# A change to a kernel

A Trainium2 kernel in Tile. Each change is traced through the code before it is run; then its result is given, and at the end why.

## The reference

~~~python
import numpy as np
import jax
import jax.numpy as jnp
def _softmax(x, axis=-1):
    return jax.nn.softmax(x, axis=axis)
def _gelu(x):
    return jax.nn.gelu(x, approximate=True)
def _silu(x):
    return jax.nn.silu(x)
def _sigmoid(x):
    return jax.nn.sigmoid(x)
def _layernorm(x, axis=-1, eps=1e-05):
    m = jnp.mean(x, axis=axis, keepdims=True)
    v = jnp.var(x, axis=axis, keepdims=True)
    return (x - m) / jnp.sqrt(v + eps)
def _scatter_add(tgt, idx, src, axis=0):
    return tgt.at[idx].add(src)
def _segment_sum(src, seg, n):
    return jax.ops.segment_sum(src, seg, n)
kernel_name = 'mk_adaln_d1_jaxref_r4_bd6188'
def setup_inputs(seed: int=0):
    np.random.seed(seed)
    _w = jnp.asarray
    def _L0_attn_setup():
        import jax, jax.numpy as jnp
        import numpy as np
        D_MODEL = 256
        N_HEADS = 16
        SEQ_LEN = 512
        BATCH = 4
        D_HEAD = D_MODEL // N_HEADS
        key = jax.random.key(seed)
        ks = jax.random.split(key, 5)
        s = 1.0 / np.sqrt(D_MODEL)
        x = jax.random.normal(ks[0], (BATCH, SEQ_LEN, D_MODEL), dtype=jnp.float32)
        W_qkv = jax.random.uniform(ks[1], (3 * D_MODEL, D_MODEL), jnp.float32, -s, s)
        b_qkv = jax.random.uniform(ks[2], (3 * D_MODEL,), jnp.float32, -s, s)
        W_o = jax.random.uniform(ks[3], (D_MODEL, D_MODEL), jnp.float32, -s, s)
        b_o = jax.random.uniform(ks[4], (D_MODEL,), jnp.float32, -s, s)
        return {'x': x, 'W_qkv': W_qkv, 'b_qkv': b_qkv, 'W_o': W_o, 'b_o': b_o}
    _L0_attn_in = _L0_attn_setup()
    def _L0_ffn_setup():
        import jax, jax.numpy as jnp
        import numpy as np
        D_MODEL, D_FF, N_EXPERTS, TOP_K = (256, 512, 8, 2)
        B, S = (2, 512)
        key = jax.random.key(seed)
        k1, k2, k3, k4 = jax.random.split(key, 4)
        scale = 0.02
        return {'x': jax.random.normal(k1, (B, S, D_MODEL), dtype=jnp.float32), 'gate_w': jax.random.normal(k2, (D_MODEL, N_EXPERTS), dtype=jnp.float32) * scale, 'w1': jax.random.normal(k3, (N_EXPERTS, D_MODEL, D_FF), dtype=jnp.float32) * scale, 'w2': jax.random.normal(k4, (N_EXPERTS, D_FF, D_MODEL), dtype=jnp.float32) * scale}
    _L0_ffn_in = _L0_ffn_setup()
    _L0_c = _w((lambda *s: np.random.randn(*s).astype(np.float32) * 0.05)(4, 256))
    _L0_wmod = _w((lambda *s: np.random.randn(*s).astype(np.float32) * 0.05)(256, 6 * 256) * 256 ** (-0.5))
    _d = {'L0_attn_x': _L0_attn_in['x'], 'L0_attn_W_qkv': _L0_attn_in['W_qkv'], 'L0_attn_b_qkv': _L0_attn_in['b_qkv'], 'L0_attn_W_o': _L0_attn_in['W_o'], 'L0_attn_b_o': _L0_attn_in['b_o'], 'L0_ffn_gate_w': _L0_ffn_in['gate_w'], 'L0_ffn_w1': _L0_ffn_in['w1'], 'L0_ffn_w2': _L0_ffn_in['w2'], 'L0_c': _L0_c, 'L0_wmod': _L0_wmod}
    _x0 = _d['L0_attn_x']
    _d['L0_attn_x'] = jax.random.normal(jax.random.fold_in(jax.random.key(seed), 1), (4, 1024, 256), dtype=_x0.dtype)
    del _x0
    return _d
def reference(L0_attn_x, L0_attn_W_qkv, L0_attn_b_qkv, L0_attn_W_o, L0_attn_b_o, L0_ffn_gate_w, L0_ffn_w1, L0_ffn_w2, L0_c, L0_wmod):
    def _L0_attn_ref(x, W_qkv, b_qkv, W_o, b_o):
        import jax, jax.numpy as jnp
        import numpy as np
        D_MODEL = 256
        N_HEADS = 16
        SEQ_LEN = 512
        BATCH = 4
        D_HEAD = D_MODEL // N_HEADS
        b, t, d = x.shape
        qkv = x @ W_qkv.T + b_qkv
        qkv = qkv.reshape(b, t, 3, N_HEADS, D_HEAD)
        Q, K, V = jnp.moveaxis(qkv, 2, 0)
        Q = Q.transpose(0, 2, 1, 3)
        K = K.transpose(0, 2, 1, 3)
        V = V.transpose(0, 2, 1, 3)
        scores = jnp.einsum('bhqd,bhkd->bhqk', Q, K) / np.sqrt(D_HEAD)
        causal = jnp.triu(jnp.full((t, t), -jnp.inf, dtype=scores.dtype), k=1)
        attn = jax.nn.softmax(scores + causal, axis=-1)
        O = jnp.einsum('bhqk,bhkd->bhqd', attn, V)
        O = O.transpose(0, 2, 1, 3).reshape(b, t, d)
        return O @ W_o.T + b_o
    def _L0_ffn_ref(x, gate_w, w1, w2):
        import jax, jax.numpy as jnp
        import numpy as np
        D_MODEL, D_FF, N_EXPERTS, TOP_K = (256, 512, 8, 2)
        B, S = (2, 512)
        router_logits = jnp.einsum('bsd,de->bse', x, gate_w)
        top_logits, top_idx = jax.lax.top_k(router_logits, TOP_K)
        top_w = jax.nn.softmax(top_logits, axis=-1)
        combine = jnp.sum(jax.nn.one_hot(top_idx, N_EXPERTS, dtype=x.dtype) * top_w[..., None], axis=-2)
        h = jax.nn.silu(jnp.einsum('bsd,edf->ebsf', x, w1))
        y = jnp.einsum('ebsf,efd->ebsd', h, w2)
        out = jnp.einsum('ebsd,bse->bsd', y, combine)
        return out
    x = L0_attn_x
    mod = (_silu(L0_c) @ L0_wmod).reshape(L0_c.shape[0], 6, 1, -1)
    sa, ca, ga, sb, cb, gb = (mod[:, 0], mod[:, 1], mod[:, 2], mod[:, 3], mod[:, 4], mod[:, 5])
    ga = (2 * (ga >= 0) - 1) * jnp.maximum(jnp.abs(ga), 0.25)
    gb = (2 * (gb >= 0) - 1) * jnp.maximum(jnp.abs(gb), 0.25)
    h = _layernorm(x, axis=-1) * (1 + ca) + sa
    x = x + ga * _L0_attn_ref(h, L0_attn_W_qkv, L0_attn_b_qkv, L0_attn_W_o, L0_attn_b_o)
    h = _layernorm(x, axis=-1) * (1 + cb) + sb
    x = x + gb * _L0_ffn_ref(h, L0_ffn_gate_w, L0_ffn_w1, L0_ffn_w2)
    return x
_drawn_inputs = setup_inputs
def setup_inputs(seed=0):
    import zlib
    import numpy as np
    out = dict(_drawn_inputs(seed))
    spreads = {}
    factors = {'L0_attn_W_qkv': 7.467,
     'L0_attn_b_qkv': 8.0,
     'L0_attn_W_o': 5.903,
     'L0_attn_b_o': 21.513,
     'L0_ffn_gate_w': 4.912,
     'L0_ffn_w1': 4.274,
     'L0_ffn_w2': 4.233,
     'L0_c': 3.062,
     'L0_wmod': 3.011}
    for name, (base, spread) in spreads.items():
        noise = np.random.default_rng([zlib.crc32(name.encode()), seed]).standard_normal(out[name].shape)
        drawn = base * np.exp(spread * noise) if base else spread * noise
        out[name] = jnp.asarray(drawn.astype(out[name].dtype))
    for name, factor in factors.items():
        out[name] = (out[name] * factor).astype(out[name].dtype)
    return out
~~~

## The kernel

This version passes the check below. Parts that the changes do not touch are left out, as marked.

~~~python
from collections import deque
from contextlib import ExitStack
import concourse.bass as bass
import concourse.tile as tile
from concourse import mybir
from concourse.masks import make_identity
from concourse._compat import with_exitstack
F32 = mybir.dt.float32
I32 = mybir.dt.int32
BF16 = mybir.dt.bfloat16
AF = mybir.ActivationFunctionType
ALU = mybir.AluOpType
AX = mybir.AxisListType
PSUM = bass.MemoryType.PSUM
DRAM = bass.MemoryType.DRAM
P = 128
D = 256
NDC = D // P
H = 16
DH = D // H
HW = 32
NQD = H * HW // P
E = 8
FF = 512
NFC = FF // P
BLK = 256
RW = D + 3
EPS = 1e-5
MASKED = -(2.0**127)
SCALE = 1.0 / DH**0.5
def layer_norm_pieces(nc, pool, x_b, eps, tag):
# ... lines 32 to 34 left out
    def stats(t):
        st = pool.tile([P, 6], F32, tag=f"st{tag}", name=f"st{tag}")
# ... lines 37 to 60 left out
    nc.scalar.activation(out, ps, AF.Identity, bias=bias, scale=scale)
# ... lines 62 to 79 left out
):
    nc = tc.nc
    B, T, _ = x.shape
    NT = T // P
    NH = T // 512
    NTOK = B * T
# ... lines 86 to 88 left out
    NB = NFULL + NHALF
    EARLY = -(-(2 * (NTOK - T) - E * (BLK - 1)) // BLK)
    ROWS = NTOK + BLK
    JUNK = E * ROWS
    const = ctx.enter_context(tc.tile_pool(name="const", bufs=1))
    xpool = ctx.enter_context(tc.tile_pool(name="xpool", bufs=1))
    dram = ctx.enter_context(tc.tile_pool(name="dram", bufs=1, space=DRAM))
    slots = dram.tile([JUNK + BLK, RW], F32, name="slots")
    blank = dram.tile([BLK, RW], F32, name="blank")
    mods = dram.tile([B, 4, D], F32, name="mods")
    def ctile(shape, name, dtype=F32):
        return const.tile(shape, dtype, tag=name, name=name)
# ... lines 101 to 110 left out
    for j in range(4):
        nc.gpsimd.affine_select(
            out=extra, in_=extra, compare_op=ALU.not_equal, fill=-1.0, base=-HW * j - DH,
            pattern=[[0, 1]], channel_multiplier=1,
# ... lines 115 to 117 left out
    nc.gpsimd.affine_select(
        out=cmask[:, 512 - P : 512], in_=cmask[:, 512 - P : 512], compare_op=ALU.is_ge, fill=MASKED,
        base=0, pattern=[[-1, P]], channel_multiplier=1,
    )
    qmask, unit = ctile([P, P], "qmask", BF16), ctile([P, P], "unit", BF16)
    nc.gpsimd.tensor_copy(qmask, cmask[:, 512 - P : 512])
    nc.gpsimd.tensor_copy(unit, ident)
    lower, upto = ctile([P, E, E], "lower"), ctile([P, E, E], "upto")
    for mask, op in ((lower, ALU.is_gt), (upto, ALU.is_ge)):
        nc.gpsimd.memset(mask, 1.0)
        nc.gpsimd.affine_select(
            out=mask, in_=mask, compare_op=op, fill=0.0, base=0,
            pattern=[[1, E], [-1, E]], channel_multiplier=0,
        )
    before, ones = ctile([P, P], "before"), ctile([P, P], "ones")
    nc.gpsimd.memset(ones, 1.0)
    nc.gpsimd.memset(before, 1.0)
    nc.gpsimd.affine_select(
        out=before, in_=before, compare_op=ALU.is_gt, fill=0.0, base=0,
        pattern=[[1, P]], channel_multiplier=-1,
    )
    def counted(pattern, name, base=0, channel=0):
        shape = [P, *(n for _, n in pattern)]
        i = ctile(shape, name + "_i", I32)
        nc.gpsimd.iota(i, pattern=pattern, base=base, channel_multiplier=channel)
        f = ctile(shape, name)
        nc.gpsimd.tensor_copy(f, i)
        return i, f
    token = counted([[T, B], [P, NT]], "token", 0, 1)[0]
    batch = counted([[1, B], [0, NT]], "batch")[1]
    batches = counted([[0, BLK // P], [1, B]], "batches")[1]
    ebase = counted([[ROWS, E]], "ebase")[1]
    steps = counted([[BLK, NTOK // BLK]], "steps")[1]
    sizes = EARLY, NFULL - EARLY, NHALF
    blocks = counted([[1, max(sizes)]], "blocks")[1]
    tables = [ctile([P, 2, n], f"table{i}", I32) for i, n in enumerate(sizes)]
    blank_at = ctile([P, E], "blank_at", I32)
    taken, taken2 = ctile([P, E + 1], "taken"), ctile([P, E + 1], "taken2")
    cumt = ctile([P, NT + 1, E], "cumt")
    nc.gpsimd.memset(cumt, 0.0)
    eps = ctile([P, 1], "eps")
    nc.gpsimd.memset(eps, EPS)
    top_w = ctile([P, B, 2, NT], "top_w")
    modT = ctile([P, 4, B], "modT")
# ... lines 162 to 215 stand in the diff
    def apart(inst, group, others, reason):
        for o in others:
            tc.declare_no_dep(inst, group=o, reason=reason)
        tc.add_to_no_dep_group(group, inst)
    def in_order(inst):
        tc.keep_in_program_order(inst)
    def route_pieces(b, misc):
        route = {}
        def begin():
            route["md"] = tmp("md", [P, 2, D])
            for k in range(2):
                nc.sync.dma_start(out=route["md"][:, k, :], in_=mods[b, 2 + k, :].partition_broadcast(P))
            route["ln"], route["ln_pieces"] = layer_norm_pieces(nc, rp, xs[b], eps, "b")
        def ln(*ks):
            for k in ks:
                route["ln_pieces"][k]()
        def row(t):
            if t == 0:
                route["hr"], route["lg"] = tmp("hr", [P, NT, RW]), tmp("lg", [P, NT, E])
            mv, rs = route["ln"]
            r = route["hr"][:, t, 0:D]
            in_order(nc.vector.scalar_tensor_tensor(
                r, xs[b][:, t, :], mv[:, t, 0:1], route["md"][:, 0, :], ALU.subtract, ALU.mult
            ))
            nc.vector.scalar_tensor_tensor(r, r, rs[:, t : t + 1], route["md"][:, 1, :], ALU.mult, ALU.add)
        def turned(half, dc):
            if dc == 0:
                route["h2T"] = tmp("h2T", [P, NDC, 512])
            ps = misc()
            for i in range(4):
                nc.tensor.transpose(
                    ps[:, i * P : (i + 1) * P], route["hr"][:, 4 * half + i, dc * P : (dc + 1) * P], ident
                )
            nc.scalar.copy(route["h2T"][:, dc, :], ps)
        def logits(half):
            ps = misc()
            for i in range(4):
                for dc in range(NDC):
                    nc.tensor.matmul(
                        ps[:, i * E : (i + 1) * E], route["h2T"][:, dc, i * P : (i + 1) * P], gw[:, dc, :],
# ... lines 256 to 348 left out
        ps = misc()[:, 0:E]
# ... lines 350 to 398 left out
    def early_pieces(misc):
# ... lines 400 to 406 left out
        def rest():
# ... lines 408 to 440 left out
    NJ = BLK // P
# ... lines 442 to 447 left out
        table, at = tables[grid[i][0]], grid[i][1]
# ... lines 449 to 478 left out
        for dc in range(NDC):
# ... lines 480 to 483 left out
    def hidden(xt, w, bank, hs):
        n = xt.shape[2]
        nf = 512 // n
        for fc0 in range(0, NFC, nf):
            ps = bank().rearrange("p (c n) -> p c n", n=n)
            for k in range(nf):
                fc = fc0 + k
                for dc in range(NDC):
                    nc.tensor.matmul(
                        ps[:, k, :], w[:, dc, fc * P : (fc + 1) * P], xt[:, dc, :],
                        start=(dc == 0), stop=(dc == NDC - 1),
                    )
            nc.scalar.activation(hs[:, fc0 : fc0 + nf, :], ps, AF.Silu)
        return hs
    def answered(i, xb, hs, w, gs, ps, y):
# ... lines 499 to 505 left out
        for j in range(nj):
            nc.vector.tensor_tensor(y[:, j, :], ps[:, j, :], gs[:, j, :], ALU.mult)
            added = nc.gpsimd.indirect_dma_start(
                out=out_rows, out_offset=bass.IndirectOffsetOnAxis(ap=xb[:, j, D : D + 1].bitcast(I32), axis=0),
                in_=y[:, j, :], in_offset=None, bounds_check=NTOK - 1, oob_is_err=False, compute_op=ALU.add,
            ).ins
            others = (f"block{i}", "begun last") if i < FIRST else (f"block{i}",)
            apart(added, f"block{i}", others, "a token is once at most in a block, and early ones have none of the last batch")
    FIRST = 2
    with ExitStack() as actx:
        def pool(name, bufs, **kw):
            return actx.enter_context(tc.tile_pool(name=name, bufs=bufs, **kw))
        xnp = pool("xnp", 1)
        apool = pool("apool", 1)
        ocp = pool("ocp", 3)
        nrm = pool("nrm", 2)
        wgp = pool("wgp", 1)
        small = pool("small", 3)
        htp = pool("htp", 1)
        qkc = pool("qkc", 2)
        pp = pool("pp", 10)
        mxp = pool("mxp", 3)
        dnp = actx.enter_context(tc.tile_pool(name="dnp", bufs=3, space=DRAM))
        ps_sc = pool("ps_sc", 7, space=PSUM)
        ps_av = pool("ps_av", 1, space=PSUM)
        def atile(shape, name):
            return apool.tile(shape, F32, tag=name, name=name)
        def load(ap_in, shape, name, eng=nc.sync):
# ... lines 534 to 557 stand in the diff
        qTs, kTs = [None] * 3, [None] * 3
        for i in ((NU - 3) % 3, (NU - 2) % 3):
            qTs[i], kTs[i] = atile([P, T], f"qT{i}"), atile([P, T], f"kT{i}")
# ... lines 561 to 579 stand in the diff
                for f in pieces:
                    f()
                st["hT", b] = htp.tile([P, NDC, T], F32, tag="hT", name="hT")
            def piece(half, dc):
                def run():
                    if dc == 0:
                        st["xn", b] = normalized(nc, xnp, xs[b], *st["ln", b], half, "a")
                    transposed(
                        nc, misc(), st["xn", b], dc, ident,
                        st["hT", b][:, dc, half * 512 : (half + 1) * 512],
                        scale1[:, dc, b : b + 1], modT[:, dc, b : b + 1],
                    )
                return run
            out = [piece(h, dc) for h in range(NH) for dc in range(NDC)]
            return [lambda f=out[0]: (begin(), f())] + out[1:]
        def v_pieces(b):
            def piece(t):
                def run():
                    ps = misc()
                    for dc in range(NDC):
                        nc.tensor.matmul(
                            ps[:, 0:D], st["hT", b][:, dc, t * P : (t + 1) * P], wv_s[:, dc, :],
                            start=(dc == 0), stop=(dc == NDC - 1),
                        )
                    nc.vector.tensor_tensor(
                        vaug[b % 2][:, t, :, 0:DH],
                        ps[:, 0:D].rearrange("p (h d) -> p h d", d=DH),
                        bv_s.rearrange("p (h d) -> p h d", d=DH),
                        ALU.add,
                    )
                return run
            return [piece(t) for t in range(NT)]
        def qk_pieces(b, c):
            def piece(which, part):
                def run():
                    if part == 0:
                        st[which, b, c] = qkc.tile([P, T], F32, tag=which, name=which)
                    w = wq_s if which == "qc" else wk_s
                    cols = slice(part * 256, (part + 1) * 256)
                    ps = misc()[:, 0:256]
                    for dc in range(NDC):
                        nc.tensor.matmul(
                            ps, w[:, dc, c * P : (c + 1) * P], st["hT", b][:, dc, cols],
                            start=(dc == 0), stop=(dc == NDC - 1),
                        )
                    bias, scale = (bq_s, SCALE) if which == "qc" else (bk_s, 1.0)
                    nc.scalar.activation(
                        st[which, b, c][:, cols], ps, AF.Identity, bias=bias[:, c : c + 1], scale=scale
                    )
                return run
            return [piece(w, part) for part in range(T // 256) for w in ("qc", "kc")]
        def spread(u):
            def run():
                b, qd = divmod(u, NQD)
                nc.sync.dma_start(out=qTs[u % 3][DH : P : HW, :], in_=zrows)
                for src, dst in ((st["qc", b, qd // 2], qTs[u % 3]), (st["kc", b, qd // 2], kTs[u % 3])):
                    for j in range(4):
                        r = 64 * (qd % 2) + DH * j
                        nc.sync.dma_start(out=dst[HW * j : HW * j + DH, :], in_=src[r : r + DH, :])
            return run
        m_steps = (
            [(3 - i, 0) for i in range(4)] + [(4 + i, 0) for i in range(4)] + [(7 - i, 1) for i in range(4)]
        )
        def m_step(u, i, j):
            qt, kb = m_steps[i]
            half = qt // 4
            last = kb == half
            n = (qt % 4 + 1) * P if last else 512
            ps = bank("ps_max")
            r = HW * j
            nc.tensor.matmul(
                ps[:, 0:n], qTs[u % 3][r : r + HW, qt * P : (qt + 1) * P],
                kTs[u % 3][r : r + HW, kb * 512 : kb * 512 + n], start=True, stop=True,
            )
            if not last:
                if ("mf", u) not in st:
                    st["mf", u] = mxp.tile([P, 4, 4], F32, tag="mf", name="mf")
                nc.vector.tensor_reduce(st["mf", u][:, j, qt - 4 : qt - 3], ps, AX.X, ALU.max)
                return
            if ("mx", u, half) not in st:
                st["mx", u, half] = mxp.tile([P, 4, 4], F32, tag="mx", name="mx")
            nc.vector.tensor_tensor_reduce(
                out=unused[:, 0:n], in0=ps[:, 0:n], in1=cmask[:, 512 - n : 512], scale=1.0,
                scalar=st["mf", u][:, j, qt - 4 : qt - 3] if kb else MASKED, op0=ALU.add, op1=ALU.max,
                accum_out=st["mx", u, half][:, j, qt % 4 : qt % 4 + 1],
            )
        def max_rows(u, half):
            def run():
                ps = misc()[0:16, 0:P]
                nc.tensor.transpose(ps, st["mx", u, half].rearrange("p j i -> p (j i)"), ident)
                rows = mxp.tile([16, P], F32, tag="rows", name="rows")
                nc.scalar.copy(rows, ps)
                nc.sync.dma_start(
# ... lines 673 to 678 stand in the diff
            r0 = max(0, kt - 4 * qb) * P
            n = 512 - r0
            ps = bank("ps_s")
            r = HW * j
            nc.tensor.matmul(
                ps[:, 0:n], kTs[u % 3][r : r + HW, kt * P : (kt + 1) * P],
                qTs[u % 3][r : r + HW, qb * 512 + r0 : (qb + 1) * 512], start=True, stop=kt < 4 * qb,
            )
            return ps
        def weigh(i, scores, tiled):
            qb, kt = s_steps[i]
            n = 512 - max(0, kt - 4 * qb) * P
            if kt >= 4 * qb:
                w = HW if tiled else P
                for ps in scores:
                    for k in range(0, P, w):
                        nc.tensor.matmul(ps[k : k + w, 0:P], qmask[:, k : k + w], unit, start=False, stop=True)
            return [exponential(ps, n) for ps in scores]
        def exponential(ps, n):
            pt = pp.tile([P, 512], F32, tag="pt", name="pt")
            nc.scalar.activation(pt[:, 0:n], ps[:, 0:n], AF.Exp)
            return pt
        def av_step(u, i, pts):
            b, qd = divmod(u, NQD)
            qb, kt = s_steps[i]
            r0 = max(0, kt - 4 * qb) * P
            if kt == 0:
                st["av"] = ps_av.tile([P, 512], F32, tag="av", name="av")
            av = st["av"]
            for j in range(4):
                nc.tensor.matmul(
                    av[HW * j : HW * (j + 1), r0:512], vaug[b % 2][:, kt, 4 * qd + j, :],
                    pts[j][:, 0 : 512 - r0], start=(kt == 0), stop=(kt == 4 * qb + 3),
# ... lines 712 to 717 left out
            if ("oc", b, qd // 2) not in st:
                st["oc", b, qd // 2] = ocp.tile([P, T], F32, tag="oc", name="oc")
            oc = st["oc", b, qd // 2]
# ... lines 721 to 726 left out
            def invert():
# ... lines 728 to 731 left out
                nc.sync.dma_start(
                    out=rec[at : at + 64, :], in_=inv.unsqueeze(1).to_broadcast([4, DH, 512])
                )
                st["rec", u, qb] = rec
            def divide():
                rec = st.pop(("rec", u, qb))
                nc.gpsimd.tensor_tensor(
                    oc[at : at + 64, cols], oc[at : at + 64, cols], rec[at : at + 64, :], ALU.mult
                )
            return [invert, divide]
        def gate_pieces(b):
            def load():
                st["ga"] = ga = wgp.tile([P, D], F32, tag="ga", name="ga")
                nc.sync.dma_start(out=ga, in_=mods[b, 0, :].partition_broadcast(P))
            def gate_bias():
                in_order(nc.vector.tensor_tensor(st["ga"], bo_s, st["ga"], ALU.mult))
            def add(t):
                in_order(nc.vector.tensor_tensor(xs[b][:, t, :], xs[b][:, t, :], st["ga"], ALU.add))
            def weigh():
                st["wg", b] = wgp.tile([P, 2, D], F32, tag="wg", name="wg")
                nc.gpsimd.tensor_tensor(
                    st["wg", b], wo_s, st["ga"].unsqueeze(1).to_broadcast([P, 2, D]), ALU.mult
                )
            return [load, gate_bias] + [lambda t=t: add(t) for t in range(NT)], [load, weigh]
        def wo_pieces(b):
            def piece(t):
                def run():
                    ps = misc()
                    for c in range(2):
                        nc.tensor.matmul(
                            ps[:, 0:D], st["oc", b, c][:, t * P : (t + 1) * P], st["wg", b][:, c, :],
                            start=(c == 0), stop=(c == 1),
                        )
                    nc.vector.tensor_tensor(xs[b][:, t, :], xs[b][:, t, :], ps[:, 0:D], ALU.add)
                    if t % 4 == 3:
                        at = slice(t - 3, t + 1)
                        begun = nc.sync.dma_start(out=out_view[b, :, at, :], in_=xs[b][:, at, :]).ins
                        if b < B - 1:
                            apart(begun, "begun", ("begun",), "each token is written once")
                        else:
                            others = "begun", "begun last", *(f"block{i}" for i in range(FIRST))
# ... lines 773 to 787 stand in the diff
                w = xs[1 + i].rearrange("p t d -> p (t d)")
                kc = qkc.tile([P, T], F32, tag="kc", name="kc")
                xb = kc[:, 0 : NJ * RW].rearrange("p (j d) -> p j d", d=RW)
                fetch_rows(i, xb)
                half = NDC * FF
                wa, wb = load_weights(
                    i, w[:, 0:half].rearrange("p (c f) -> p c f", f=FF),
                    w[:, half : 2 * half].rearrange("p (c d) -> p c d", d=D),
                )
                first[i].update(xb=xb, wa=wa, wb=wb)
            def prepare(i):
                if i == 0:
                    h = st["first hs"] = htp.tile([P, NDC, T], F32, tag="hT", name="hT")
                    for k in range(FIRST):
                        first[k]["hs"] = h[:, k, :].rearrange("p (c n) -> p c n", n=BLK)
                    for name in ("xt", "y"):
                        qc = qkc.tile([P, T], F32, tag="qc", name="qc")
                        for k in range(FIRST):
                            first[k][name] = qc[:, 512 * k : 512 * (k + 1)].rearrange("p (a n) -> p a n", n=BLK)
                f = first[i]
                share = mxp.tile([P, 4, 4], F32, tag="mf", name="mf")[:, 0:NJ, 0:B]
                gs = xs[0][:, B + NJ * i : B + NJ * (i + 1), :]
                f["xt"] = turned(f["xb"], misc().rearrange("p (c n) -> p c n", n=BLK), f["xt"])
                f["gs"] = gates_of(f["xb"], share, gs)
            def loads():
                for i in range(FIRST):
                    load(i)
            return [*early_pieces(misc), loads, lambda: None] + [lambda i=i: prepare(i) for i in range(FIRST)]
        def first_hidden(i):
            f = first[i]
            hidden(f["xt"], f["wa"], misc, f["hs"])
        def first_answer(i):
# ... lines 820 to 826 stand in the diff
        step = 0
# ... lines 828 to 847 stand in the diff
                for k in range(B):
# ... lines 849 to 855 stand in the diff
                    choices, last = map(deque, route_pieces(b - 1, misc))
                if (b, qd, i) == (B - 1, 1, 2):
                    sends = last
                    ends, table, rest, *loads = first_pieces()
                    for k, f in enumerate((ends, table, rest)):
                        sends[k] = lambda f=f, send=sends[k]: (send(), f())
                    sends.extend(loads)
# ... lines 863 to 882 stand in the diff
                    if todo:
                        todo.popleft()()
                if gates:
                    gates.popleft()()
                early = b == B - 1 and (qd, i) < (1, 2)
                sending = early or not choices
                for _ in range(2 - i % 2 if b == B - 1 and not early else 1):
                    if choices and not (early and len(choices) < 19):
                        choices.popleft()()
                if sends and sending:
                    sends.popleft()()
                step += 1
            while b + 1 < B and len(todo) > 1:
                todo.popleft()()
            if u + 1 < NU:
                todo.appendleft(max_rows(u + 1, 1))
        finish(pending)
# ... lines 900 to 903 left out
        invert, divide = (f for _, f in soon)
# ... lines 905 to 911 left out
    with ExitStack() as ectx:
        def pool(name, bufs, **kw):
            return ectx.enter_context(tc.tile_pool(name=name, bufs=bufs, **kw))
# ... lines 915 to 950 left out
        sends.extend(lambda e=e: blanks(e) for e in range(0, E, 2))
# ... lines 952 to 955 left out
        ready, last = None, None
        for i in range(FIRST, NB + 2):
# ... lines 958 to 988 left out
            if last is not None:
                answered(
                    *last, ps_y.tile([P, NJ, D], F32, tag="y", name="ps_y"),
# ... lines 992 to 995 left out
            last = (i, xb1, hs, wb1, gs1) if ready is not None and i <= NB else None
            ready = new
def kernel(**inputs):
# ... lines 999 to 1002 left out
    def by_head(m):
        padded = np.zeros((H, HW, m.shape[1]), m.dtype)
# ... lines 1005 to 1009 left out
    wo = by_head(np.ascontiguousarray(a["attn_W_o"].T))
    wo[0, DH] = a["attn_b_o"]
# ... lines 1012 to 1028 left out
    for name, v in laid.items():
        v = np.ascontiguousarray(v)
        arrays[f"in_{name}_dram"] = v
        args.append(
            nc.dram_tensor(f"in_{name}_dram", v.shape, mybir.dt.from_np(v.dtype), kind="ExternalInput").ap()
        )
    args.append(nc.dram_tensor("out_0_dram", laid["x"].shape, F32, kind="ExternalOutput").ap())
# ... lines 1036 to 1039 left out
~~~

## The check

Each version is built for the chip and then run in the instruction-level simulator with its race detector on. The run must end, and the outputs must be finite and agree with the reference within bounds. A version can fail by a data race, a semaphore race, a deadlock, NaN or inf, wrong values, a read of memory that it has not written, or a refusal by the build. The simulator fills memory that was never written with NaN and refuses most reads of bytes that still belong to an earlier tile. Tile gives a tile its slot at its first write; tiles of one tag take their slots in the order in which the code first writes them, while other ready work may be reordered; a deadlock over slots is found when the kernel is built.

## Change 1, to the kernel above

~~~diff
--- before.py
+++ after.py
@@ -162,54 +162,7 @@
     scale1 = ctile([P, 2, B], "scale1")
     gw = ctile([P, NDC, E], "gw")
     wq_s, wk_s = ctile([P, NDC, D], "wq_s"), ctile([P, NDC, D], "wk_s")
-    with tc.tile_pool(name="setup", bufs=1) as sp, tc.tile_pool(name="setup2", bufs=2) as sp2, tc.tile_pool(
-        name="setup_ps", bufs=2, space=PSUM
-    ) as sps:
-        sc = sp.tile([P, NDC, B], F32, name="sc")
-        nc.scalar.dma_start(out=sc, in_=cT.rearrange("(c p) b -> p c b", p=P))
-        wm = sp.tile([P, NDC, 6 * D], F32, name="wm")
-        nc.scalar.dma_start(out=wm, in_=wmod.rearrange("(c p) n -> p c n", p=P))
-        for w, w_s in ((wq, wq_s), (wk, wk_s)):
-            padded = sp2.tile([P, NDC, H, HW], F32, name="padded")
-            nc.sync.dma_start(out=padded, in_=w.rearrange("(c p) (h w) -> p c h w", p=P, w=HW))
-            nc.gpsimd.tensor_copy(w_s.rearrange("p c (h d) -> p c h d", d=DH), padded[:, :, :, 0:DH])
-        nc.scalar.activation(sc, sc, AF.Silu)
-        ps_m = sps.tile([P, 4, B], F32, name="ps_m")
-        for n in range(4):
-            for dc in range(NDC):
-                nc.tensor.matmul(
-                    ps_m[:, n, :], wm[:, dc, n * P : (n + 1) * P], sc[:, dc, :],
-                    start=(dc == 0), stop=(dc == NDC - 1),
-                )
-        nc.vector.tensor_copy(modT, ps_m)
-        nc.vector.tensor_scalar(scale1[:, 0:2, :], modT[:, 2:4, :], 1.0, None, ALU.add)
-        rest = sp.tile([B, 4, D], F32, name="rest")
-        for n in range(2):
-            ps_g = sps.tile([B, 512], F32, name="ps_g")
-            for dc in range(NDC):
-                nc.tensor.matmul(
-                    ps_g, sc[:, dc, :], wm[:, dc, 512 * (n + 1) : 512 * (n + 2)],
-                    start=(dc == 0), stop=(dc == NDC - 1),
-                )
-            nc.vector.tensor_copy(rest[:, 2 * n : 2 * n + 2, :], ps_g.rearrange("b (i d) -> b i d", d=D))
-        rows = sp.tile([B, 4, D], F32, name="rows")
-        g = rest[:, 0:4:3, :]
-        sg = sp.tile([B, 2, D], F32, name="sg")
-        nc.gpsimd.tensor_scalar(sg, g, 0.0, 2.0, ALU.is_ge, ALU.mult)
-        nc.vector.scalar_tensor_tensor(g, g, -1.0, g, ALU.mult, ALU.max)
-        nc.vector.tensor_scalar(g, g, 0.25, None, ALU.max)
-        nc.vector.scalar_tensor_tensor(rows[:, 0:2, :], sg, -1.0, g, ALU.add, ALU.mult)
-        nc.gpsimd.tensor_scalar(rows[:, 2, :], rest[:, 2, :], 1.0, None, ALU.add)
-        nc.gpsimd.tensor_copy(rows[:, 3, :], rest[:, 1, :])
-        nc.scalar.dma_start(out=mods, in_=rows)
-    with tc.tile_pool(name="fill", bufs=1) as fp:
-        fill = fp.tile([P, BLK // P, RW], F32, name="fill")
-        nc.gpsimd.memset(fill, 0.0)
-        nc.gpsimd.iota(
-            fill[:, :, D].bitcast(I32), pattern=[[0, BLK // P]], base=NTOK, channel_multiplier=0
-        )
-        for rows in (blank, slots[JUNK : JUNK + BLK, :]):
-            nc.scalar.dma_start(out=rows.rearrange("(p j) d -> p j d", p=P), in_=fill)
+    sc = ctile([P, NDC, B], "sc")
     rp = ctx.enter_context(tc.tile_pool(name="rp", bufs=1))
     def tmp(name, shape, dtype=F32):
         return rp.tile(shape, dtype, tag=name, name=name)
@@ -534,24 +487,36 @@
             t = atile(shape, name)
             eng.dma_start(out=t, in_=ap_in)
             return t
+        nc.scalar.dma_start(out=sc, in_=cT.rearrange("(c p) b -> p c b", p=P))
+        wm = [[pp.tile([P, 512], F32, tag="pt", name="wm") for _ in range(NDC)] for _ in range(3)]
+        def load_modulation(n, eng):
+            for dc in range(NDC):
+                eng.dma_start(out=wm[n][dc], in_=wmod[dc * P : (dc + 1) * P, 512 * n : 512 * (n + 1)])
+        load_modulation(0, nc.scalar)
+        padded = []
+        for name, w in (("qc", wq), ("kc", wk)):
+            padded.append(qkc.tile([P, T], F32, tag=name, name="padded").rearrange("p (c h w) -> p c h w", c=NDC, w=HW))
+            nc.sync.dma_start(out=padded[-1], in_=w.rearrange("(c p) (h w) -> p c h w", p=P, w=HW))
         bq_s, bk_s = atile([P, 2], "bq_s"), atile([P, 2], "bk_s")
         for src, dst in ((bq, bq_s), (bk, bk_s)):
             for a in range(2):
-                nc.scalar.dma_start(
-                    out=dst[64 * a : 64 * a + 64, :],
-                    in_=src.rearrange("(j w) n -> j w n", w=HW)[:, 0:DH, a : NQD : 2],
-                )
-        nc.vector.tensor_scalar(bq_s, bq_s, SCALE, None, ALU.mult)
+                nc.sync.dma_start(
+                    out=dst[64 * a : 64 * (a + 1), :],
+                    in_=src.rearrange("(j w) n -> j w n", w=HW)[:, 0:DH, a:NQD:2],
+                )
         wv_s = load(wv.rearrange("(c p) n -> p c n", p=P), [P, NDC, D], "wv_s")
-        bv_s = load(bv.partition_broadcast(P), [P, D], "bv_s", nc.scalar)
+        bv_s = load(bv.partition_broadcast(P), [P, D], "bv_s")
+        for n in (1, 2):
+            load_modulation(n, nc.sync)
+        wo_s = atile([P, 2, D], "wo_s")
+        for c in range(2):
+            nc.sync.dma_start(
+                out=wo_s[:, c, :], in_=wo.rearrange("(h w) d -> h w d", w=HW)[8 * c : 8 * (c + 1), 0:DH, :]
+            )
+        bo_s = load(wo[DH : DH + 1, :].to_broadcast([P, D]), [P, D], "bo_s")
+        nc.sync.dma_start(out=gw, in_=gate_w.rearrange("(c p) e -> p c e", p=P))
         for b in range(1, B):
             nc.sync.dma_start(out=xs[b], in_=x_view[b])
-        wo_s = atile([P, 2, D], "wo_s")
-        for h in range(H):
-            r = DH * (h % 8)
-            nc.sync.dma_start(out=wo_s[r : r + DH, h // 8, :], in_=wo[HW * h : HW * h + DH, :])
-        bo_s = load(wo[DH : DH + 1, :].to_broadcast([P, D]), [P, D], "bo_s")
-        nc.sync.dma_start(out=gw, in_=gate_w.rearrange("(c p) e -> p c e", p=P))
         NU = B * NQD
         vaug = [None] * 2
         vaug[B % 2] = atile([P, NT, H, HW], f"vaug{B % 2}")
@@ -561,19 +526,60 @@
         vaug[(B - 1) % 2] = atile([P, NT, H, HW], f"vaug{(B - 1) % 2}")
         i = (NU - 1) % 3
         qTs[i], kTs[i] = atile([P, T], f"qT{i}"), atile([P, T], f"kT{i}")
-        for v in vaug:
-            nc.gpsimd.memset(v[:, :, :, DH:HW], 1.0)
         for i in range(3):
             nc.gpsimd.memset(qTs[i], 0.0)
             nc.scalar.copy(kTs[i], extra.to_broadcast([P, T]))
-        unused = atile([P, 512], "unused")
+            if i < 2:
+                nc.gpsimd.tensor_copy(
+                    (wq_s, wk_s)[i].rearrange("p c (h d) -> p c h d", d=DH), padded[i][:, :, :, 0:DH]
+                )
+        for v in vaug:
+            nc.gpsimd.memset(v[:, :, :, DH:HW], 1.0)
         zrows = dnp.tile([4, T], F32, tag="zrows", name="zrows")
         nc.sync.dma_start(out=zrows, in_=qTs[0][0:4, :])
+        unused = atile([P, 512], "unused")
         st = {}
         def bank(name):
             return ps_sc.tile([P, 512], F32, tag="sc", name=name)
         def misc():
             return bank("ps_mi")
+        def modulate():
+            nc.scalar.activation(sc, sc, AF.Silu)
+            ps = bank("ps_m")[:, 0 : 4 * B].rearrange("p (n b) -> p n b", b=B)
+            for n in range(4):
+                for dc in range(NDC):
+                    nc.tensor.matmul(
+                        ps[:, n, :], wm[0][dc][:, n * P : (n + 1) * P], sc[:, dc, :],
+                        start=(dc == 0), stop=(dc == NDC - 1),
+                    )
+            nc.vector.tensor_copy(modT, ps)
+            nc.vector.tensor_scalar(scale1[:, 0:2, :], modT[:, 2:4, :], 1.0, None, ALU.add)
+        def modulate_rest():
+            def tile():
+                return ocp.tile([P, T], F32, tag="oc", name="mod")[0:B].rearrange("b (i d) -> b i d", d=D)
+            rest, rows, sg = tile(), tile(), tile()[:, 0:2]
+            for n in range(2):
+                ps = bank("ps_g")[0:B]
+                for dc in range(NDC):
+                    nc.tensor.matmul(ps, sc[:, dc, :], wm[n + 1][dc], start=(dc == 0), stop=(dc == NDC - 1))
+                in_order(nc.vector.tensor_copy(rest[:, 2 * n : 2 * n + 2, :], ps.rearrange("b (i d) -> b i d", d=D)))
+            g = rest[:, 0:4:3, :]
+            nc.vector.tensor_scalar(sg, g, 0.0, 2.0, ALU.is_ge, ALU.mult)
+            nc.vector.scalar_tensor_tensor(g, g, -1.0, g, ALU.mult, ALU.max)
+            nc.vector.tensor_scalar(g, g, 0.25, None, ALU.max)
+            nc.vector.scalar_tensor_tensor(rows[:, 0:2, :], sg, -1.0, g, ALU.add, ALU.mult)
+            nc.vector.tensor_scalar(rows[:, 2, :], rest[:, 2, :], 1.0, None, ALU.add)
+            nc.vector.tensor_copy(rows[:, 3, :], rest[:, 1, :])
+            nc.sync.dma_start(out=mods, in_=rows)
+        def blank_rows():
+            fill = ocp.tile([P, T], F32, tag="oc", name="fill")[:, 0 : BLK // P * RW]
+            fill = fill.rearrange("p (j d) -> p j d", d=RW)
+            nc.gpsimd.memset(fill, 0.0)
+            nc.gpsimd.iota(
+                fill[:, :, D].bitcast(I32), pattern=[[0, BLK // P]], base=NTOK, channel_multiplier=0
+            )
+            for rows in (blank, slots[JUNK : JUNK + BLK, :]):
+                nc.sync.dma_start(out=rows.rearrange("(p j) d -> p j d", p=P), in_=fill)
         def ln_pieces(b):
             def begin():
                 st["ln", b], pieces = layer_norm_pieces(nc, small, xs[b], eps, "a")
@@ -673,6 +679,27 @@
                     out=qTs[u % 3][DH : P : HW, half * 512 : (half + 1) * 512], in_=rows
                 )
             return run
+        def m_alone(u, i):
+            qt, kb = m_steps[i]
+            half = qt // 4
+            last = kb == half
+            n = (qt % 4 + 1) * P if last else 512
+            kind = ("mx", u, half) if last else ("mf", u)
+            if kind not in st:
+                st[kind] = mxp.tile([P, 4, 4], F32, tag=kind[0], name=kind[0])
+            pss = []
+            for j in range(4):
+                pss.append(bank("ps_max"))
+                r = HW * j
+                nc.tensor.matmul(
+                    pss[j][:, 0:n], qTs[u % 3][r : r + HW, qt * P : (qt + 1) * P],
+                    kTs[u % 3][r : r + HW, kb * 512 : kb * 512 + n], start=True, stop=not last,
+                )
+            if last:
+                for ps in pss:
+                    nc.tensor.matmul(ps[:, n - P : n], unit, qmask, start=False, stop=True)
+            for j, ps in enumerate(pss):
+                nc.vector.tensor_reduce(st[kind][:, j, qt % 4 : qt % 4 + 1], ps[:, 0:n], AX.X, ALU.max)
         s_steps = [(qb, kt) for qb in range(NH) for kt in range(4 * qb + 4)]
         def s_step(u, i, j):
             qb, kt = s_steps[i]
@@ -773,15 +800,6 @@
                             apart(begun, "begun last", others, "the first blocks have no tokens of the last batch")
                 return run
             return [piece(t) for t in range(NT)]
-        for f in (
-            ln_pieces(0) + qk_pieces(0, 0) + [spread(0)] + qk_pieces(0, 1)
-            + [spread(1)] + v_pieces(0)
-        ):
-            f()
-        for i in range(len(m_steps)):
-            for j in range(4):
-                m_step(0, i, j)
-        max_rows(0, 0)()
         first = [{} for _ in range(FIRST)]
         def first_pieces():
             def load(i):
@@ -820,7 +838,7 @@
             f = first[i]
             ps = misc().rearrange("p (j d) -> p j d", d=D)
             answered(i, f["xb"], f["hs"], f["wb"], f["gs"], ps, f["y"])
-        todo = deque([max_rows(0, 1)])
+        todo = deque()
         soon = deque()
         gates, choices, sends = deque(), deque(), deque()
         pending = None
@@ -828,20 +846,57 @@
         def finish(av):
             for k, f in enumerate(av_step(*av)):
                 soon.append((step + 3 + 2 * k, f))
+        modulate()
+        ln0, keys0 = ln_pieces(0), qk_pieces(0, 0)
+        for f in ln0:
+            f()
+        nc.vector.tensor_scalar(bq_s, bq_s, SCALE, None, ALU.mult)
+        for f in keys0 + [spread(0), modulate_rest] + qk_pieces(0, 1) + [spread(1)]:
+            f()
+        values = deque(v_pieces(0))
+        for i in range(4):
+            m_alone(0, i)
+        values.popleft()()
+        max_rows(0, 0)()
+        for i in range(4, 8):
+            m_alone(0, i)
+            while len(values) > 7 - i:
+                values.popleft()()
+        blank_rows()
+        st["rest"] = ln_pieces(1) + qk_pieces(1, 0), v_pieces(1) + qk_pieces(1, 1)
+        todo.extend(st["rest"][0][:10])
+        gates.extend(gate_pieces(0)[0])
+        def four_heads(u, i):
+            pts = weigh(i, [s_step(u, i, j) for j in range(4)], True)
+            if pending is not None:
+                finish(pending)
+            return u, i, pts
+        for i in range(8, 12):
+            m_alone(0, i)
+            pending = four_heads(0, i - 8)
+        nc.vector.tensor_tensor(st["mx", 0, 1], st["mx", 0, 1], st["mf", 0], ALU.max)
+        max_rows(0, 1)()
+        for i in range(4):
+            m_alone(1, i)
+            todo.popleft()()
+        todo.appendleft(max_rows(1, 0))
+        step = 4
         for u in range(NU):
             b, qd = divmod(u, NQD)
             if u + 2 < NU:
                 spread(u + 2)()
-            if qd == 0 and b + 1 < B:
+            if u > 0 and qd == 0 and b + 1 < B:
                 st["rest"] = ln_pieces(b + 1) + qk_pieces(b + 1, 0), v_pieces(b + 1) + qk_pieces(b + 1, 1)
             if b + 1 < B:
                 one, two = st["rest"]
-                todo.extend((one[:10], one[10:], two[:10], two[10:])[qd])
+                if u > 0:
+                    todo.extend((one[:10], one[10:], two[:10], two[10:])[qd])
             if qd == 1 and 0 < b < B - 1:
                 todo.extend(wo_pieces(b - 1))
             if qd == 0:
                 biases, weights = gate_pieces(b)
-                gates.extend(biases)
+                if u > 0:
+                    gates.extend(biases)
             if qd == 2 and b < B - 1:
                 gates.extend(weights)
             if u == NU - 2:
@@ -849,7 +904,7 @@
                     nc.sync.dma_start(out=gb[:, k, :], in_=mods[k, 1, :].partition_broadcast(P))
             if qd == 2 and 0 < b < B - 1:
                 choices, sends = map(deque, route_pieces(b - 1, misc))
-            for i in range(len(s_steps)):
+            for i in range(4 if u == 0 else 0, len(s_steps)):
                 if (b, qd, i) == (B - 1, 0, 7):
                     todo.extend(wo_pieces(b - 1))
                 if (b, qd, i) == (B - 1, 0, 8):
@@ -863,20 +918,19 @@
                 if (b, qd, i) == (B - 1, 1, 4):
                     gates.extend(weights)
                 pts, scores = [], []
-                together = u + 1 == NU
-                for j in range(4):
+                if u + 1 == NU:
+                    pending = four_heads(u, i)
+                for j in range(4 if u + 1 < NU else 0):
                     scores.append(s_step(u, i, j))
-                    if u + 1 < NU:
-                        m_step(u + 1, i, (j + 2) % 4)
-                    if together and j == 3:
-                        pts.extend(weigh(i, scores, True))
-                    elif j % 2 and not together:
+                    m_step(u + 1, i, (j + 2) % 4)
+                    if j % 2:
                         pts.extend(weigh(i, scores[j - 1 :], j == 1))
-                    if j == (3 if together else 1) and pending is not None:
+                    if j == 1 and pending is not None:
                         finish(pending)
-                if u + 1 < NU and m_steps[i] == (4, 0):
-                    todo.appendleft(max_rows(u + 1, 0))
-                pending = u, i, pts
+                if u + 1 < NU:
+                    pending = u, i, pts
+                    if m_steps[i] == (4, 0) and u > 0:
+                        todo.appendleft(max_rows(u + 1, 0))
                 while soon and soon[0][0] <= step:
                     soon.popleft()[1]()
                 for _ in range(2 if (b, qd) == (B - 1, 0) else 1):
~~~

### Trace

1. The diff, hunk by hunk.
 - The setup and fill pools go, with their 2 PSUM slots. `sc` becomes a const tile of 2·4·4 = 32 bytes a partition.
 - The loads are rewritten. `wm` is six `pp` tiles of tag "pt"; `padded` takes one "qc" and one "kc" slot of `qkc`; `wo_s` loads in 2 DMAs instead of 16.
 - The memsets are reordered. The w_s copies move, and `modulate`, `modulate_rest` and `blank_rows` are added on `ps_sc` and `ocp`.
 - `m_alone` is new: four "sc" banks, tags "mx" and "mf".
 - The old prologue is dropped. A new one runs unit 0's maxima, its first four score steps and unit 1's first four maximum steps.
 - The main loop starts at i=4 for u=0, and `four_heads` replaces the `together` branch.

2. Shapes of the new loads. `wm[n][dc]` is [128,512] from `wmod[dc*P:(dc+1)*P, 512*n:512*(n+1)]`; three n cover 1536 = 6·256 columns. `padded` is [P,1024], split as c=2, h=16, w=32, and 2·16·32 = 1024. `wo_s[:, c, :]` is [128,256] against [8,16,256], equal at 32768 elements. Is a 128 against 8×16 view accepted? The retained `dst` load pairs [64,2] with [4,16,2], and `rec[at : at + 64, :]` pairs 64 rows with [4, DH, 512], so the form is in use. Row 16h'+w of half c receives head 8c+h', which is what the old `r = DH * (h % 8)` gave.

3. Slots of "pt": 10. The six wm tiles are written first, then read by `modulate` and `modulate_rest`, both of which precede the first `exponential`. Later, `four_heads` holds four pending and four new tiles, 8 ≤ 10. Nothing there waits on itself.

4. `modulate`: `sc` arrives by DMA and Silu runs in place. `ps` is 16 columns of one bank. Each n finishes both dc matmuls before the next `start=True`. The Trainium skill's PSUM page says that `first_mm` clears the bank's bits but not its data, so finished columns keep their values. `modT` and `scale1` are written before `ln0` reads them in `transposed`.

5. `modulate_rest`: three "oc" slots for `rest`, `sg` and `rows`. Each is [4,4,256] or its first two planes. Row 0 and 1 come from g planes 0 and 3, row 2 from rest 2 plus 1, row 3 from rest 1. That is the old arithmetic, with three operations moved to Vector. All operands start at partition 0 in SBUF, and the only PSUM read is one input per copy. `rows` planes 0 to 3 are all written before `dma_start(out=mods, in_=rows)`. The first reader of `mods` is the gate `load`, extended into `gates` later and popped inside the main loop.

6. `blank_rows`: a fourth "oc" tile. Could it wait for ever? It needs one of the three "oc" slots to come free; `rest`'s last reader, for one, is the copy to `rows[:, 3, :]`, which waits on nothing traced after it. `fill` is 2·259 = 518 of 1024 columns, memset before the iota. The real `oc` tile follows once one of the three slots is free. The `blank` and `slots` writes come before any routing piece is called.

7. Weights: `wq_s` and `wk_s` are copied at i=0 and i=1 from `padded`, before `keys0` runs. `bq_s` is scaled after `ln0` and before `keys0`, so the bias is scaled once. For "qc" with 2 slots: padded, qc(0,0), then qc(0,1) in padded's slot after the Pool copy. qc(1,0) needs qc(0,0) released; its last reader is `spread(1)`, which runs in the prologue before any qc(1,0) piece.

8. Single `hT` slot: does the first ln piece of batch 1 come before the readers of `hT` 0 are written? `values` has 8 pieces. One pops after i=3. At i=4 `while len(values) > 7 - i` reduces 7 to 3, then i=5, 6, 7 leave 2, 1, 0. All qk pieces of batch 0 have run too. Batch 1's four ln pieces pop after that, in the loop with `m_alone(1, i)`. No reader of the old tile is left behind.

9. `m_alone` values. At i=0, qt=3, kb=0, n=512, last. The score matmuls have `stop=False`, then `unit` as stationary and `qmask` as moving adds qmask[q,k] to columns 384 to 511. `cmask` keeps q−k ≥ 0 in that block, so k > q is masked in [q,k] orientation. `weigh` uses the transpose for [k,q], so the orders differ correctly. At i=4, qt=4, kb=0: not last, `stop=True`, written to mf column 0, equal to `qt - 4`. At i=11, qt=4, kb=1, n=128: mx column 0. The missing combination with mf is closed by `nc.vector.tensor_tensor(st["mx", 0, 1], ..., st["mf", 0], ALU.max)`. All 16 columns of each are written.

10. Banks: 7 "sc" plus 1 "av" is 8. `m_alone` takes four and `four_heads` four more. The eighth waits for the first reduce, whose matmuls are already issued. The pattern is a K=32 row tile followed by a K=128 matmul in one bank, each in its own bank per head; `weigh` with `tiled` False already does that, so no two heads share a bank.

11. The zero and maximum rows. `spread` zeroes rows 16, 48, 80, 112 of qTs. `m_alone(0, 0..3)` reads columns 0 to 511, then `max_rows(0, 0)` overwrites only those. i=4..11 read columns 512 and up, still zero. `four_heads(0, 0..3)` uses qb=0, columns 0 to 511 with maxima present. `max_rows(0, 1)` comes before s_steps[4]=(1,0). Unit 1: `m_alone(1, 0..3)` precedes the queued `max_rows(1, 0)`, and m_step(1, 4..11) finishes in u=0. The `u > 0` guard prevents a second one.

12. Loop accounting. `step = 4` matches the old count at i=4. Pending (0,3) is finished there at j=1. At u=0, todo holds 1+6 items for 8 steps. Gates hold 10 items, so two `add` pieces run in u=1, well before `wo_pieces(0)` at u=5 and the second `load` at qd=2. For u+1==NU, `four_heads` finishes the old pending before the assignment replaces it, in the old order.

13. Space: the setup pools are removed and 32 bytes added. The full SBUF total cannot be formed from the printed lines, but the growth is small.

14. Weighing: no step leaves an open fault. The riskiest new access is the read of unit 0's second-half maxima, closed by the added `ALU.max` with `st["mf", 0]`. Next is the reuse of the one `hT` slot, closed by the `while len(values) > 7 - i` drain. The remaining doubt is in lines left out and in exact SBUF room. The forecast is that it passes.

Verdict before the run: it passes the check (chance of passing: 83 in 100).

### Result

The version passed the check.

## Why change 1 passed

A near version gave wrong values:

~~~text
output 0 (4, 1024, 256): relative error 5.950e-01 (under 2e-2 is asked for); farthest at (0, 446, 48): -7.200772285461426 for 7.033106327056885
~~~

From that version to this one:

~~~diff
--- before.py
+++ after.py
@@ -848,5 +848,9 @@
                 soon.append((step + 3 + 2 * k, f))
         modulate()
-        for f in ln_pieces(0) + qk_pieces(0, 0) + [spread(0), modulate_rest] + qk_pieces(0, 1) + [spread(1)]:
+        ln0, keys0 = ln_pieces(0), qk_pieces(0, 0)
+        for f in ln0:
+            f()
+        nc.vector.tensor_scalar(bq_s, bq_s, SCALE, None, ALU.mult)
+        for f in keys0 + [spread(0), modulate_rest] + qk_pieces(0, 1) + [spread(1)]:
             f()
         values = deque(v_pieces(0))
~~~

The easiest place to break it is the query bias. `qk_pieces` computes `AF.Identity` with `bias=bias[:, c : c + 1], scale=scale`, and the Trainium skill's ScalarE page gives `out = func(scale * in + bias)`: the scale multiplies the matmul result, not the bias. The query bias must therefore already hold `SCALE`, which is 1.0 / 16**0.5 = 0.25. The change deletes `nc.vector.tensor_scalar(bq_s, bq_s, SCALE, None, ALU.mult)` from the load section. It puts the same line back after `ln0` and before `keys0`, ahead of the first reader of `bq_s`, so the bias is scaled exactly once; `bk_s` needs none, its scale being 1.0.

The near version differs from this one only in that line and in the split of `ln_pieces(0)` from `qk_pieces(0, 0)` that makes room for it. It ran with a query bias four times too large in every batch, hence finite but wrong scores. Its message gives a relative error of 5.950e-01, farthest at (0, 446, 48), and names no instruction, but the differing lines leave the missing scale as the cause. The rule comes from that page and from the code. The passing kernel before the change was protected by the deleted line.

The trace in hindsight. The forecast was right. Step 7 decided it: it placed the scaling after `ln0` and before `keys0`, "so the bias is scaled once", though it did not say that the old line had been deleted, and step 14 ranked other accesses as riskier. One false count: step 1 gives the removed setup and fill pools "their 2 PSUM slots"; `setup_ps` has `bufs=2` and two names, `ps_m` and `ps_g`, so 4 slots; nothing rests on it. The other counts hold, among them 32 bytes for `sc`, 7 to 3 to 0 in `values`, and 1+6 items in `todo`. Step 13 rested on left-out lines for the space total; the pass settles that the build found room. On a chip: not run.

To carry over. When a load section is rewritten and an in-place adjustment of a loaded operand moves with it, check that the adjustment still runs exactly once before the first reader; where the reference scales the sum of product and bias, a bias added after ScalarE's `scale` must carry that scale itself.
